# A change to a kernel

A Trainium2 kernel in Tile. Each change is traced through the code before it is run; then its result is given, and at the end why.

## The inputs

From the reference program:

~~~python
kernel_name = 'mk_decoder_preln_d4_seqx_r4_38baa7'
~~~

The reference program's inputs, by name, type and shape:

~~~text
x: float32 [16, 128, 256]
ctx_768: float32 [16, 128, 192]
L0_attn_Wq: float32 [256, 256]
L0_attn_bq: float32 [256]
L0_attn_Wk: float32 [256, 256]
L0_attn_bk: float32 [256]
L0_attn_Wv: float32 [256, 256]
L0_attn_bv: float32 [256]
L0_attn_Wo: float32 [256, 256]
L0_attn_bo: float32 [256]
L0_xattn_Wq: float32 [256, 256]
L0_xattn_bq: float32 [256]
L0_xattn_Wk: float32 [192, 256]
L0_xattn_bk: float32 [256]
L0_xattn_Wv: float32 [192, 256]
L0_xattn_bv: float32 [256]
L0_xattn_Wo: float32 [256, 256]
L0_xattn_bo: float32 [256]
L0_xattn_ln_gamma: float32 [256]
L0_xattn_ln_beta: float32 [256]
L0_ffn_Wr: float32 [256, 32]
L0_ffn_br: float32 [32]
L0_ffn_Wg_s: float32 [256, 128]
L0_ffn_bg_s: float32 [128]
L0_ffn_Wu_s: float32 [256, 128]
L0_ffn_bu_s: float32 [128]
L0_ffn_Wd_s: float32 [128, 256]
L0_ffn_bd_s: float32 [256]
L0_ffn_Wg: float32 [32, 256, 128]
L0_ffn_bg: float32 [32, 128]
L0_ffn_Wu: float32 [32, 256, 128]
L0_ffn_bu: float32 [32, 128]
L0_ffn_Wd: float32 [32, 128, 256]
L0_ffn_bd: float32 [32, 256]
L1_attn_W_q: float32 [256, 256]
L1_attn_W_k: float32 [256, 256]
L1_attn_W_v: float32 [256, 256]
L1_attn_W_o: float32 [256, 256]
L1_attn_centers: float32 [16, 64, 16]
L1_attn_log_scales: float32 [16, 64]
L1_attn_amplitudes: float32 [16, 64]
L1_xattn_Wq: float32 [256, 1024]
L1_xattn_Wk: float32 [192, 1024]
L1_xattn_Wv: float32 [192, 1024]
L1_xattn_Wo: float32 [1024, 256]
L1_xattn_bo: float32 [256]
L1_ffn_w_gate: float32 [1024, 256]
L1_ffn_w_up: float32 [1024, 256]
L1_ffn_w_down: float32 [256, 1024]
L2_attn_norm_w: float32 [256]
L2_attn_out_w_blk: float32 [256, 512]
L2_attn_out_b_blk: float32 [256]
L2_attn_f_in_w: float32 [1288, 256]
L2_attn_f_conv_w: float32 [768, 4]
L2_attn_f_conv_b: float32 [768]
L2_attn_f_dt_bias: float32 [8]
L2_attn_f_A_log: float32 [8]
L2_attn_f_D: float32 [8]
L2_attn_f_gnorm_w: float32 [512]
L2_attn_f_out_w: float32 [256, 512]
L2_attn_b_in_w: float32 [1288, 256]
L2_attn_b_conv_w: float32 [768, 4]
L2_attn_b_conv_b: float32 [768]
L2_attn_b_dt_bias: float32 [8]
L2_attn_b_A_log: float32 [8]
L2_attn_b_D: float32 [8]
L2_attn_b_gnorm_w: float32 [512]
L2_attn_b_out_w: float32 [256, 512]
L2_xattn_Wq: float32 [256, 512]
L2_xattn_Wk: float32 [192, 512]
L2_xattn_Wv: float32 [192, 512]
L2_xattn_Wout: float32 [512, 256]
L2_xattn_bout: float32 [256]
L2_ffn_Wg: float32 [256, 8]
L2_ffn_W1: float32 [8, 256, 512]
L2_ffn_W2: float32 [8, 512, 256]
L3_attn_proj_w: float32 [256, 256]
L3_attn_proj_b: float32 [256]
L3_attn_wq: float32 [16, 16, 16]
L3_attn_wk: float32 [16, 16, 16]
L3_xattn_Wq: float32 [256, 512]
L3_xattn_Wk: float32 [192, 512]
L3_xattn_Wv: float32 [192, 512]
L3_xattn_Wo: float32 [512, 256]
L3_xattn_bo: float32 [256]
L3_ffn_W_fc: float32 [1024, 256]
L3_ffn_b_fc: float32 [1024]
L3_ffn_A_fc: float32 [16, 256]
L3_ffn_B_fc: float32 [1024, 16]
L3_ffn_W_proj: float32 [256, 1024]
L3_ffn_b_proj: float32 [256]
L3_ffn_A_proj: float32 [16, 1024]
L3_ffn_B_proj: float32 [256, 16]
~~~

## The kernel

This version passes the check below. Parts that the changes do not touch are left out, as marked.

~~~python
from contextlib import ExitStack
import concourse.bass as bass
import concourse.tile as tile
from concourse import bass_isa, mybir
from concourse.masks import make_identity
from concourse._compat import with_exitstack
F = mybir.dt.float32
BF = mybir.dt.bfloat16
U32 = mybir.dt.uint32
AF = mybir.ActivationFunctionType
ALU = mybir.AluOpType
AX = mybir.AxisListType
PSUM = bass.MemoryType.PSUM
P = 128
B = 16
T = B * P
DM = 256
DC = 192
NG = 4
GB = B // NG
GT = GB * P
EPS = 1e-5
MAGIC = 12582912.0
NEG = -1.0e30
class Decoder:
# ... lines 26 to 31 left out
        self.hp = pool("hidden", 1)
# ... lines 33 to 42 left out
        self.col = const.tile([P, a["cols"].shape[1]], F, tag="cols", name="cols")
        nc.sync.dma_start(out=self.col, in_=a["cols"])
        self.ident = const.tile([P, P], F, tag="ident", name="ident")
        make_identity(nc, self.ident)
        self.identb = const.tile([P, P], BF, tag="identb", name="identb")
        nc.vector.tensor_copy(self.identb, self.ident)
        self.ones = const.tile([P, P], F, tag="ones", name="ones")
# ... lines 50 to 52 left out
        self.tri = {}
        for name, step, mult in (("up", 1, -1), ("low", -1, 1)):
# ... lines 55 to 74 left out
        self.ps = self.psum.enter_context(self.tc.tile_pool(name="psum", bufs=1, space=PSUM))
    def close_psum(self):
        self.psum.close()
    def b1(self, name="b1"):
        return self.ps.tile([P, 512], F, tag="b1", name=name, bufs=4)
    def b2(self, name="b2"):
        return self.ps.tile([P, 1024], F, tag="b2", name=name, bufs=2)
    def small(self, shape, name, dt=F, bufs=None):
        return self.sm.tile(shape, dt, tag=f"{name}_{'x'.join(map(str, shape))}", name=name, bufs=bufs)
# ... lines 84 to 90 left out
        return self.wp.tile(shape, F, tag="w8", name=name, bufs=7)
    def load_into(self, dst, key):
        src = self.a[key]
# ... lines 94 to 108 left out
    def row(self, key):
        r = self.wp.tile([1, DM], F, tag="row", name=key, bufs=6)
        self.nc.sync.dma_start(out=r, in_=self.a[key])
        return r
    def brow(self, wk, key):
        r = wk.tile([P, DM], F, tag=key, name=key)
        self.nc.sync.dma_start(out=r, in_=self.a[key].to_broadcast([P, DM]))
        return r
    def c(self, name):
        lo, n = COLS[name]
        return self.col[:, lo : lo + n]
    def b(self, name):
        lo, n = BCAST[name]
        return self.bc[:, lo : lo + n]
    def mm(self, out, pairs, bias=None):
        n = len(pairs)
        for i, (lhsT, rhs) in enumerate(pairs):
            self.nc.tensor.matmul(out, lhsT, rhs, start=i == 0, stop=i == n - 1 and bias is None)
        if bias is not None:
            self.nc.tensor.matmul(out, self.ones[0:1, 0 : out.shape[0]], bias, start=False, stop=True)
# ... lines 129 to 132 left out
    def transpose_group(self, src, dst, width=DM, shift=None):
# ... lines 134 to 141 left out
    def rsqrt(self, out, in_, scale=1.0):
        self.nc.scalar.activation(out, in_, AF.Sqrt, bias=self.eps[:, 0:1], scale=scale)
        self.nc.vector.reciprocal(out, out)
    def norm_tokens(self, src, dst, engine=None):
        nc = self.nc
        st = self.small([P, GB, 6], "bnst")
        mv = self.small([P, GB, 2], "bnmv")
        rs = self.small([P, GB], "rstd")
# ... lines 150 to 157 left out
    def layernorm(self, g, engine=None):
        h = self.hp.tile([P, GB, DM], F, tag="h", name="h", bufs=2)
        self.norm_tokens(self.x[g], h, engine)
        return h
    def hidden_T(self, h, shift=None):
        hT = self.hp.tile([P, 2, GT], F, tag="hT", name="hT", bufs=5)
        self.transpose_group(h, hT, shift=shift)
        return hT
    def add_x(self, g, t, ps):
        self.nc.vector.tensor_tensor(self.x[g][:, t, :], self.x[g][:, t, :], ps, ALU.add)
    def project_out(self, wk, c, wo, bias, done):
        nch = c.shape[1] // P
        cT = wk.tile([P, nch, P], F, tag="cT", name="cT", bufs=2)
        for k0 in range(0, nch, 4):
            k1 = min(nch, k0 + 4)
            ps = self.b1("ctr")
            for k in range(k0, k1):
                self.nc.tensor.transpose(ps[:, (k - k0) * P : (k - k0 + 1) * P], c[:, k * P : (k + 1) * P], self.ident)
            self.evac(cT[:, k0:k1, :].rearrange("p c n -> p (c n)"), ps[:, 0 : (k1 - k0) * P])
        po = self.b1("proj")[:, 0:DM]
        self.mm(po, [(cT[:, k, :], wo[:, k, :]) for k in range(nch)], bias)
        done(po)
# ... lines 180 to 188 left out
    def pinned(self, *a, **k):
        self.tc.keep_in_program_order(self.nc.tensor.matmul(*a, **k))
    def pinned_transpose(self, out, in_):
        self.tc.keep_in_program_order(self.nc.tensor.transpose(out, in_, self.ident))
# ... lines 193 to 197 left out
        ps = self.b1("v")[:, 0:DM]
# ... lines 199 to 206 left out
        tiles = [self.b1("s16") for _ in range(4)]
        for ps in tiles:
# ... lines 209 to 225 left out
        tiles = [self.b2("st16").rearrange("p (r h a q) -> p r h a q", r=2, h=2, a=2) for _ in range(2)]
# ... lines 227 to 251 left out
        for i, st in enumerate(tiles):
# ... lines 253 to 265 left out
        ps = self.b1("o16")
# ... lines 267 to 279 left out
        ps = self.b1("o16t")
# ... lines 281 to 290 left out
        ps = self.b1("ctr")[:, 0:DM]
# ... lines 292 to 296 left out
        ps = self.b1("proj")[:, 0:DM]
# ... lines 298 to 336 left out
    def l0_attn(self):
# ... lines 338 to 342 left out
        with self.tc.tile_pool(name="l0a", bufs=1) as wk:
# ... lines 344 to 359 left out
            def prologue(g):
                hT = self.hidden_T(self.layernorm(g))
# ... lines 362 to 366 left out
                for half in range(2):
                    cols = slice(half * P, (half + 1) * P)
# ... lines 369 to 391 left out
    def l0_xattn(self):
# ... lines 393 to 400 left out
        with self.tc.tile_pool(name="l0x", bufs=1) as wk:
            bq, bv, bo = (self.brow(wk, f"L0_xattn_{n}") for n in ("bq", "bv", "bo"))
            def prologue(g):
                kT = wk.tile([P, 2, GT], F, tag="kT", name="kT", bufs=2)
                sq = self.hp.tile([P, 2, GT], F, tag="hT", name="ksq", bufs=5)
# ... lines 406 to 420 left out
                hT = self.hidden_T(self.layernorm(g))
                qp = wk.tile([P, GB, DM], F, tag="qp", name="qp", bufs=2)
                n = self.small([P, GB], "l2n")
                junk = wk.tile([P, DM], BF, tag="junk", name="junk", bufs=1)
# ... lines 425 to 459 left out
    def l0_ffn(self):
# ... lines 461 to 477 left out
        with self.tc.tile_pool(name="l0f", bufs=1) as wk:
            hTs = []
            w_all = wk.tile([P, B * E + P], F, tag="w_all", name="w_all")
            nc.gpsimd.memset(w_all[:, B * E :], 0.0)
            for g in range(NG):
                hT = self.hidden_T(self.layernorm(g))
# ... lines 484 to 520 left out
            for e in range(-1, E):
# ... lines 522 to 524 left out
                for g in range(NG):
# ... lines 526 to 537 left out
                    for t in range(GB):
                        o = (g * GB + t) * E + e
                        xt = self.x[g][:, t, :]
                        nc.vector.scalar_tensor_tensor(xt, pd[:, t, :], w_all[:, o : o + 1], xt, ALU.mult, ALU.add)
    def l1_attn(self):
        nc = self.nc
        wq, wk_, wv, wo = self.load4(["L1_attn_W_q", "L1_attn_W_k", "L1_attn_W_v", "L1_attn_W_o"])
        cb = self.slot([P, 2, 512], "centers")
        nc.sync.dma_start(out=cb.rearrange("p a n -> p (a n)"), in_=self.a["L1_centers"])
        ob = self.slot([P, 2, 512], "log_scales")
        obf = ob.rearrange("p a n -> p (a n)")
        nc.sync.dma_start(out=obf, in_=self.a["L1_log_scales"].to_broadcast([P, 1024]))
        S = lambda t: slice(t * P, (t + 1) * P)
        R = lambda j: slice(32 * j, 32 * j + 32)
        with self.tc.tile_pool(name="l1a", bufs=1) as wk:
# ... lines 553 to 579 left out
            def prologue(g):
                hT = self.hidden_T(self.layernorm(g))
                res = []
                for name, w in (("kT", wk_), ("qT", wq)):
                    if name == "kT":
                        dst, d2 = (wk.tile([P, 2, GT], F, tag=n, name=n, bufs=2) for n in ("kT", "kT2"))
                    else:
                        dst, d2 = (self.hp.tile([P, 2, GT], F, tag="hT", name=n, bufs=5) for n in ("qT", "qT2"))
# ... lines 588 to 603 left out
            def queries(s, p):
                qT, qT2 = s[0][2:]
                cols = slice(p * 256, p * 256 + 256)
                tiles = [self.b2("yq").rearrange("p (r h n) -> p r h n", r=2, h=2) for _ in range(2)]
# ... lines 608 to 627 left out
            def keys(s, t):
                kT, kT2 = s[0][:2]
                tiles = [self.b2("yk").rearrange("p (r n) -> p r n", r=2) for _ in range(2)]
# ... lines 631 to 655 left out
            def combine(g, t, v, ka, qa):
# ... lines 657 to 671 left out
                tiles = [self.b1("num")[:, 0:256] for _ in range(2)]
                cols = slice((t % 2) * P, (t % 2) * P + P)
# ... lines 674 to 724 left out
    def xattn64(self, H, names, bias, tag):
# ... lines 726 to 730 left out
        R = lambda j: slice(64 * j, 64 * j + 64)
        S = lambda t: slice(t * P, (t + 1) * P)
        units = [(g, n, t) for g in range(NG) for n in range(H // 8) for t in range(GB)]
        with self.tc.tile_pool(name=tag, bufs=1) as wk:
            bo = self.brow(wk, bias)
            hTs = {}
            def prologue(g, n):
# ... lines 738 to 740 left out
                kb = self.hp.tile([P, 4, GT], BF, tag="hT", name="kb", bufs=5)
                qb = wk.tile([P, 4, GT], BF, tag="qb", name="qb", bufs=1)
                v = [wk.tile([P, 8, 64], F, tag="v64", name="v64", bufs=6) for _ in range(GB)]
                def both(tiles, full, part):
                    for ps, (l, r) in zip(tiles, full):
                        nc.tensor.matmul(ps, l, r, start=True, stop=False)
                    for ps, (l, r) in zip(tiles, part):
                        nc.tensor.matmul(ps, l, r, start=False, stop=True)
                for i in range(0, 4, 2):
                    tiles = [self.b1("kT") for _ in range(2)]
                    cols = [slice((4 * n + i + j) * P, (4 * n + i + j + 1) * P) for j in range(2)]
# ... lines 752 to 767 left out
                for t in range(0, GB, 2):
                    tiles = [self.b1("v64") for _ in range(2)]
                    tok = [slice(g * GT + (t + j) * P, g * GT + (t + j + 1) * P) for j in range(2)]
                    cols = slice(n * 512, (n + 1) * 512)
# ... lines 772 to 787 left out
            def scores(s, t):
                st = self.b2("st64").rearrange("p (j i q) -> p j i q", j=2, i=4)
# ... lines 790 to 817 left out
            def sums(e):
                ps = self.b1("d64")[:, 0:P]
                for j in range(2):
                    for i in range(4):
                        self.pinned(ps[32 * i : 32 * i + 32, :], pick[:, j, :], e[:, j, i, :], start=j == 0, stop=j == 1)
                r = wk.tile([P, P], F, tag="r64", name="r64", bufs=2)
                nc.vector.reciprocal(r, ps)
                return r
# ... lines 826 to 839 left out
            def project(g, n, t, cT):
                ps = self.b1("proj")[:, 0:DM]
                for i in range(4):
                    self.pinned(ps, cT[:, S(i)], wo[:, 4 * n + i, :], start=i == 0, stop=i == 3)
                self.add_x(g, t, ps)
# ... lines 845 to 848 left out
            for m in range(N + 2):
                if 0 < m <= N:
                    r = sums(es[m - 1])
                if m < N:
                    t = units[m][2]
                    st = scores(state[m // GB], t)
# ... lines 855 to 861 left out
                if m > 1:
                    project(*units[m - 2], cTs.pop(m - 2))
# ... lines 864 to 867 left out
    def quantized(self, src, out, unit, engine):
        nc = self.nc
        nt = src.shape[1]
        nc.vector.tensor_reduce(unit, src, AX.X, ALU.max, apply_absolute_value=True)
        nc.vector.tensor_scalar(unit, unit, 1e-5, 1.0 / 127.0, ALU.max, ALU.mult)
        q = self.small([P, nt], "qscale")
        nc.vector.reciprocal(q, unit)
        for t in range(nt):
            engine.tensor_scalar(out[:, t, :], src[:, t, :], q[:, t : t + 1], MAGIC, ALU.mult, ALU.add)
    def l1_ffn(self):
        nc = self.nc
        ws = [self.load(f"L1_ffn_{n}") for n in ("w_gate", "w_up", "w_down")]
        with self.tc.tile_pool(name="l1f", bufs=1) as wk:
# ... lines 881 to 885 left out
            for i, w in enumerate(ws):
                flat = w.rearrange("p c n -> p (c n)")
                p16 = self.small([P, 16], "p16")
                nc.vector.tensor_reduce(
                    p16, flat.rearrange("p (a n) -> p a n", a=16), AX.X, ALU.add, apply_absolute_value=True
                )
                nc.vector.tensor_reduce(part[:, i : i + 1], p16, AX.X, ALU.add)
            ps = self.b1("wsum")[:, 0:3]
            self.mm(ps, [(self.ones, part)])
            nc.vector.tensor_scalar(mean, ps, 1.0 / (1024 * DM), 1e-5, ALU.mult, ALU.max)
            nc.vector.reciprocal(wsc, mean)
            wb = []
            for i, w in enumerate(ws):
# ... lines 899 to 901 left out
                t = wk.tile(list(w.shape), BF, tag=f"wb{i}", name=f"wb{i}")
                nc.vector.tensor_scalar(t.rearrange("p c n -> p (c n)"), flat, -MAGIC, None, ALU.add)
                wb.append(t)
            wg, wu, wd = wb
            for g in range(NG):
                h = self.layernorm(g, nc.gpsimd)
                ds = self.small([P, GB], "ds")
                self.quantized(h, h, ds, nc.gpsimd)
                hT = wk.tile([P, 2, GT], BF, tag="hTb", name="hTb", bufs=2)
                self.transpose_group(h, hT, shift=-MAGIC)
                sg = self.small([P, 2, GB], "sg")
                for i in range(2):
                    nc.vector.tensor_scalar(sg[:, i, :], ds, mean[:, i : i + 1], None, ALU.mult)
                for t in range(GB):
                    y = wk.tile([P, 1, 1024], F, tag="gy", name="gy", bufs=3)
                    for n in range(2):
                        o = slice(n * 512, (n + 1) * 512)
                        ps = self.b2("gu")
                        for i, w in enumerate((wg, wu)):
                            self.mm(
                                ps[:, i * 512 : (i + 1) * 512], [(hT[:, k, t * P : (t + 1) * P], w[:, k, o]) for k in range(2)]
                            )
                        nc.scalar.activation(y[:, 0, o], ps[:, 0:512], AF.Silu, scale=sg[:, 0, t : t + 1])
                        up = wk.tile([P, 512], F, tag="up", name="up", bufs=2)
                        nc.scalar.activation(up, ps[:, 512:1024], AF.Copy, scale=sg[:, 1, t : t + 1])
                        nc.gpsimd.tensor_tensor(y[:, 0, o], y[:, 0, o], up, ALU.mult)
                    dy = self.small([P, 1], "dy")
                    self.quantized(y, y, dy, nc.vector)
                    nc.gpsimd.tensor_scalar(dy, dy, mean[:, 2:3], None, ALU.mult)
                    yT = wk.tile([P, 8, P], BF, tag="yT", name="yT", bufs=2)
                    for n in range(2):
                        ps = self.b1("ytr")
                        for k in range(4):
                            o = (4 * n + k) * P
                            nc.tensor.transpose(ps[:, k * P : (k + 1) * P], y[:, 0, o : o + P], self.ident)
                        nc.scalar.activation(
                            yT[:, 4 * n : 4 * n + 4, :].rearrange("p c n -> p (c n)"), ps, AF.Identity, bias=shift
                        )
                    po = self.b1("down")[:, 0:DM]
                    self.mm(po, [(yT[:, k, :], wd[:, k, :]) for k in range(8)])
                    xt = self.x[g][:, t, :]
                    nc.vector.scalar_tensor_tensor(xt, po, dy[:, 0:1], xt, ALU.mult, ALU.add)
    def l2_attn(self):
        nc = self.nc
        CH, NH = 768, 8
        dirs = ("f", "b")
        wz, wx, pw = {}, {}, {}
        for d in dirs:
            wz[d] = self.load(f"L2_{d}_wz")
            wx[d] = self.load(f"L2_{d}_wx")
        ow = self.slot([P, 2, 2, 512], "out_w")
# ... lines 953 to 959 stand in the diff
                    for k in range(2):
                        nc.vector.tensor_scalar(w[:, k, :], w[:, k, :], self.c("L2_norm_w")[:, k : k + 1], None, ALU.mult)
            pw = wk.tile([P, 2, 4, DM], F, tag="pw", name="pw")
            for i, d in enumerate(dirs):
                for c in range(4):
                    ps = self.b1("pw")[:, 0:DM]
                    self.mm(ps, [(ow[:, i, k, c * P : (c + 1) * P], wb[:, 2 * i + k, :]) for k in range(2)])
                    nc.vector.tensor_scalar(pw[:, i, c, :], ps, self.c(f"L2_{d}_gnorm")[:, c : c + 1], None, ALU.mult)
            na = wk.tile([P, 2, NH], F, tag="na", name="na")
# ... lines 969 to 1091 stand in the diff
        nc = self.nc
        E, CAP = 8, T // 8
        NB = B + E - 1
        I32 = mybir.dt.int32
        wg = self.wp.tile([P, 2, E], F, tag="wg2", name="wg2")
        self.load_into(wg, "L2_ffn_Wg")
        hs = self.tc.dram_tile([NB * P, DM], F, name="hs")
        ys = self.tc.dram_tile([NB * P, DM], F, name="ys")
        with self.tc.tile_pool(name="l2f", bufs=1) as wk:
            tile_ = lambda shape, name, dt=F, bufs=1: wk.tile(shape, dt, tag=name, name=name, bufs=bufs)
            zero = tile_([P, DM], "zero")
            nc.gpsimd.memset(zero, 0.0)
            for b in range(NB):
                nc.sync.dma_start(out=hs[b * P : (b + 1) * P, :], in_=zero)
            onesb = tile_([P, P], "onesb", BF)
            nc.gpsimd.memset(onesb, 1.0)
            upb = tile_([P, P], "upb", BF)
            nc.gpsimd.tensor_copy(upb, self.tri["up"])
            bits = tile_([P, 15, 3, E], "bits", I32)
            for i in range(15):
# ... lines 1112 to 1120 left out
            run = [tile_([P, 8 + B, E], f"run{i}", BF) for i in range(2)]
# ... lines 1122 to 1128 left out
            for g in range(NG):
                hg = h[:, g * GB : (g + 1) * GB, :]
                self.norm_tokens(self.x[g], hg)
                hT = self.hidden_T(hg)
                for t in range(GB):
                    o = (g * GB + t) * E
                    self.mm(logits[:, o : o + E], [(hT[:, k, t * P : (t + 1) * P], wg[:, k, :]) for k in range(2)])
            p3 = tile_([P, B, E], "p3")
            flat = lambda a: a.rearrange("p t e -> p (t e)")
            m = self.small([P, B], "m16")
            l3 = logits.rearrange("p (t e) -> p t e", e=E)
            nc.vector.tensor_reduce(m, l3, AX.X, ALU.max)
            bcast = lambda a: a.unsqueeze(2).to_broadcast([P, B, E])
            over_t = lambda a: a.unsqueeze(1).to_broadcast([P, B, E])
            nc.vector.tensor_tensor(p3, l3, bcast(m), ALU.subtract)
            nc.scalar.activation(flat(p3), flat(p3), AF.Exp)
            nc.vector.tensor_reduce(m, p3, AX.X, ALU.add)
            nc.vector.reciprocal(m, m)
            nc.vector.tensor_tensor(p3, p3, bcast(m), ALU.mult)
# ... lines 1148 to 1150 left out
            mask = tile_([P, 3, B, E], "mask", BF)
            count = tile_([P, 3, E], "count")
            step = tile_([P, E], "step", I32)
            for i in range(14, -1, -1):
                nc.vector.tensor_tensor(
                    cand, bits[:, i], thr.unsqueeze(1).to_broadcast([P, 3, E]), ALU.bitwise_or
                )
                nc.vector.tensor_tensor(
                    mask,
                    p3.unsqueeze(1).to_broadcast([P, 3, B, E]),
                    cand.bitcast(F).unsqueeze(2).to_broadcast([P, 3, B, E]),
# ... lines 1162 to 1164 left out
                self.mm(ps, [(onesb, mask.rearrange("p j t e -> p (j t e)"))])
                nc.vector.tensor_reduce(count, ps.rearrange("p (j t e) -> p j e t", j=3, e=E), AX.X, ALU.add)
                nc.vector.tensor_scalar(count, count, CAP - 0.5, float(1 << (2 * i)), ALU.is_ge, ALU.mult)
                with nc.allow_low_precision(reason="whole numbers of two bits"):
                    nc.vector.tensor_reduce(step, count.rearrange("p j e -> p e j"), AX.X, ALU.add)
                nc.vector.tensor_tensor(thr, thr, step, ALU.bitwise_or)
            thrf = over_t(thr.bitcast(F))
            def ranks(mask):
                nc.vector.tensor_copy(run[0][:, 8:, :], mask)
                for i, k in enumerate((1, 2, 4, 8)):
                    src, dst = run[i % 2], run[1 - i % 2]
                    nc.vector.tensor_tensor(dst[:, 8:, :], src[:, 8:, :], src[:, 8 - k : 8 + B - k, :], ALU.add)
                ps = self.b1("rank")
                self.mm(ps[:, 0 : B * E], [(upb, flat(mask)), (onesb, flat(run[0][:, 7 : 7 + B, :]))])
                self.mm(ps[:, B * E : (B + 1) * E], [(onesb, run[0][:, 7 + B, :])])
                return ps[:, 0 : B * E].rearrange("p (t e) -> p t e", e=E), ps[:, B * E : (B + 1) * E]
            above = tile_([P, B, E], "above", BF)
            equal = tile_([P, B, E], "equal", BF)
            nc.vector.tensor_tensor(above, p3, thrf, ALU.is_gt)
            nc.vector.tensor_tensor(equal, p3, thrf, ALU.is_equal)
            _, n = ranks(above)
            rest = self.small([P, E], "rest8")
            nc.vector.tensor_scalar(rest, n, -1.0, float(CAP), ALU.mult, ALU.add)
            rank, _ = ranks(equal)
# ... lines 1189 to 1214 left out
            for i, k in enumerate((1, 2, 4)):
                src, dst = ends[i % 2], ends[1 - i % 2]
# ... lines 1217 to 1246 left out
            hbs, hTs, ws, yTs = {}, {}, {}, {}
# ... lines 1248 to 1265 left out
            def tokens(b):
# ... lines 1267 to 1269 left out
                hTs[b] = wk.tile([P, 2, P], F, tag="hTs", name="hTs", bufs=3)
                nc.vector.tensor_copy(hTs[b].rearrange("p c n -> p (c n)"), ps)
            def first_product(b):
                ps = self.b1("h1")
                hT = hTs.pop(b)
# ... lines 1275 to 1305 left out
            for t in range(B):
# ... lines 1307 to 1310 left out
                xt = self.x[t // GB][:, t % GB, :]
                nc.vector.scalar_tensor_tensor(xt, back, gate[:, t : t + 1], xt, ALU.mult, ALU.add)
    def l3_attn(self):
        nc = self.nc
        pw = self.load("L3_proj_wT")
# ... lines 1316 to 1319 left out
        with self.tc.tile_pool(name="l3a", bufs=1) as wk:
# ... lines 1321 to 1335 left out
            for g in range(NG):
                hT = self.hidden_T(self.layernorm(g))
# ... lines 1338 to 1348 left out
            with self.tc.tile_pool(name="l3ps", bufs=1, space=PSUM) as pp:
                self.l3_units(wk, pp, wqk, pT, v, slot1, mts)
            self.open_psum()
    def l3_units(self, wk, pp, wqk, pT, v, slot1, mts):
# ... lines 1353 to 1356 left out
        def pinned(*a, **k):
            self.tc.keep_in_program_order(nc.tensor.matmul(*a, **k))
        def project(hg):
            half, o = hg // 2, (hg % 2) * P
            qT, kT = (self.slot([P, T], n) for n in ("qT", "kT"))
            qb, kb = (self.hp.tile([P, T], BF, tag="hT", name=n, bufs=5) for n in ("qb", "kb"))
            heads[hg] = qT, kT, qb, kb
            for g in range(NG):
                gs = slice(g * GT, (g + 1) * GT)
                ps = [one(n) for n in ("q", "k")]
                for i in range(2):
                    self.mm(ps[i], [(wqk[:, i, half, o : o + P], pT[half][:, gs])])
                nc.scalar.copy(qT[:, gs], ps[0])
                nc.scalar.activation(kT[:, gs], ps[1], AF.Identity, bias=slot1)
                nc.gpsimd.tensor_copy(qb[:, gs], qT[:, gs])
                nc.gpsimd.tensor_copy(kb[:, gs], kT[:, gs])
# ... lines 1373 to 1410 left out
        def finish(u, sb):
# ... lines 1412 to 1416 left out
            rs = self.small([P, GB, 4], "rsum")
# ... lines 1418 to 1422 left out
            xt = self.x[g][:, :, hg * 64 : (hg + 1) * 64]
            nc.gpsimd.tensor_tensor(xt, xt, c, ALU.add)
        mxs = maxima()
        for _ in range(32 + 8):
            next(mxs, None)
        before, done = None, None
# ... lines 1429 to 1435 left out
        for u in range(16):
# ... lines 1437 to 1439 left out
            for kt in range(B):
                ks = slice(kt * P, (kt + 1) * P)
                e = wk.tile([P, 4, GT], F, tag="e", name="e", bufs=3)
                for jj in (1, 0):
                    next(mxs, None)
                    ps = pp.tile([P, 2, GT], F, tag="st", name="st", bufs=2)
                    for i in range(2):
                        j = 2 * jj + i
                        pinned(ps[:, i, :], kT[r(j), ks], qT[r(j), gs], start=True, stop=True)
                    nc.scalar.activation(e[:, 2 * jj : 2 * jj + 2, :], ps, AF.Exp, scale=1.0 / 16.0)
# ... lines 1450 to 1454 left out
                if kt == 0:
                    acc = None
                if acc is None:
                    acc = pp.tile([P, GT], F, tag="acc", name="acc", bufs=1)
                before = u, kt, e, acc
# ... lines 1460 to 1462 left out
    def l3_ffn(self):
        nc = self.nc
        ws = [self.load("L3_W_fcT"), self.load("L3_W_projT")]
        bp = self.row("L3_ffn_b_proj")
        outv = self.out.rearrange("(g b s) d -> g s b d", b=GB, s=P)
        with self.tc.tile_pool(name="l3f", bufs=1) as wk:
# ... lines 1469 to 1473 left out
            for i, w in enumerate(ws):
                nc.vector.tensor_reduce(
                    mx[:, i : i + 1], w.rearrange("p c n -> p (c n)"), AX.X, ALU.max, apply_absolute_value=True
# ... lines 1477 to 1481 left out
            nc.vector.reciprocal(inv, sc)
            for i, (w, a, b) in enumerate(((ws[0], "A_fc", "BT_fc"), (ws[1], "A_proj", "BT_proj"))):
# ... lines 1484 to 1489 left out
                for c in range(w.shape[1]):
                    for o in range(0, width, step):
                        ps = self.b1("lora")[:, 0:step]
                        self.mm(ps, [(lora[a][:, c * P : (c + 1) * P], lora[b][:, o : o + step])])
                        wt = w[:, c, o : o + step]
                        nc.vector.scalar_tensor_tensor(wt, ps, 2.0, wt, ALU.mult, ALU.add)
            wf, wp = ws
            for g in range(NG):
                hT = self.hidden_T(self.layernorm(g))
                y = wk.tile([P, 8, GT], F, tag="y", name="y", bufs=2)
                for c in range(8):
                    ps = self.b1("fc")
                    self.mm(ps, [(wf[:, k, c * P : (c + 1) * P], hT[:, k, :]) for k in range(2)])
                    nc.scalar.activation(y[:, c, :], ps, AF.Gelu, bias=self.c("L3_b_fc")[:, c : c + 1])
                for t in range(GB):
                    po = self.b1("pr")[:, 0:DM]
                    self.mm(po, [(y[:, c, t * P : (t + 1) * P], wp[:, c, :]) for c in range(8)], bp)
                    self.add_x(g, t, po)
                nc.sync.dma_start(out=outv[g], in_=self.x[g])
LAYERS = [
    f"l{n}_{part}" for n in range(4) for part in ("attn", "xattn", "ffn")
]
@with_exitstack
def kernel_body(ctx: ExitStack, tc: tile.TileContext, a: dict, out: bass.AP):
# ... lines 1514 to 1516 left out
    d.close_psum()
COLS = {}
BCAST = {}
def _layout(inputs):
    import numpy as np
    i = {k: np.asarray(v) for k, v in inputs.items()}
    col = lambda v: v.reshape(-1, P).T
    conv = lambda w: w.reshape(6, P, 4).transpose(1, 0, 2).reshape(P, 24)
    cols = {
        "L0_attn_bq": col(i["L0_attn_bq"]),
        "L0_attn_bk": col(i["L0_attn_bk"]),
        "L0_xattn_bk": col(i["L0_xattn_bk"]),
        "L0_bg_s": col(i["L0_ffn_bg_s"]),
        "L0_bu_s": col(i["L0_ffn_bu_s"]),
        "L0_bg": i["L0_ffn_bg"].T,
        "L0_bu": i["L0_ffn_bu"].T,
        "L2_norm_w": col(i["L2_attn_norm_w"]),
        "L3_proj_b": col(i["L3_attn_proj_b"]),
        "L3_b_fc": col(i["L3_ffn_b_fc"]),
    }
# ... lines 1537 to 1542 stand in the diff
        "ln_gamma": i["L0_xattn_ln_gamma"],
        "ln_beta": i["L0_xattn_ln_beta"],
# ... lines 1545 to 1551 stand in the diff
        for name, v in parts.items():
            table[name] = (lo, v.shape[axis])
            lo += v.shape[axis]
    a = {
        "x": i["x"].reshape(T, DM),
        "ctxT": i["ctx_768"].reshape(T, DC).T,
        "cols": np.concatenate(list(cols.values()), 1),
        "bcast": np.concatenate(list(bcast.values()))[None],
    }
    for n in ("L0_attn_W", "L0_xattn_W"):
        for k in "qkvo":
            a[n + k] = i[n + k]
    for n in ("L0_attn_bv", "L0_attn_bo", "L0_xattn_bq", "L0_xattn_bv", "L0_xattn_bo", "L0_ffn_bd_s",
              "L1_xattn_bo", "L2_attn_out_b_blk", "L2_xattn_bout", "L3_attn_proj_b", "L3_xattn_bo", "L3_ffn_b_proj"):
        a[n] = i[n][None]
    for n in ("Wr", "Wg_s", "Wu_s", "Wd_s", "Wg", "Wu", "Wd", "bd"):
        a[f"L0_ffn_{n}"] = i[f"L0_ffn_{n}"]
    turned = lambda v: np.swapaxes(v.reshape(2, 4, 2, -1), 1, 2)
    a["L1_attn_W_q"], a["L1_attn_W_k"] = i["L1_attn_W_q"], i["L1_attn_W_k"]
    a["L1_attn_W_v"] = turned(i["L1_attn_W_v"].T).reshape(DM, DM).T
    a["L1_attn_W_o"] = turned(i["L1_attn_W_o"]).reshape(DM, DM)
    a["L1_amp"] = turned(i["L1_attn_amplitudes"]).reshape(4, 4, 64).swapaxes(0, 1).reshape(4, 256)
    cen = np.zeros((8, 16, 2, 8, 64), np.float32)
# ... lines 1575 to 1584 left out
    for d in "fb":
        wT = i[f"L2_attn_{d}_in_w"].T
        a[f"L2_{d}_wz"], a[f"L2_{d}_wx"] = wT[:, 0:512], wT[:, 512:]
    a["L2_wbT"] = i["L2_attn_out_w_blk"].T
    a["L3_proj_wT"] = i["L3_attn_proj_w"].T
    for n in ("wq", "wk"):
        w = np.zeros((2, 8, 16, 8, 32), np.float32)
# ... lines 1592 to 1596 left out
    for n in ("fc", "proj"):
        a[f"L3_A_{n}"] = i[f"L3_ffn_A_{n}"]
        a[f"L3_BT_{n}"] = i[f"L3_ffn_B_{n}"].T
    return {k: np.ascontiguousarray(v) for k, v in a.items()}
def kernel(**inputs):
# ... lines 1602 to 1605 left out
    for name, v in _layout(inputs).items():
        arrays[f"in_{name}_dram"] = v
        aps[name] = nc.dram_tensor(f"in_{name}_dram", v.shape, mybir.dt.from_np(v.dtype), kind="ExternalInput").ap()
    out = nc.dram_tensor("out_0_dram", (T, DM), F, kind="ExternalOutput").ap()
# ... lines 1610 to 1613 left out
~~~

## The check

Each version is built for the chip and then run in the instruction-level simulator with its race detector on. The run must end, and the outputs must be finite and agree with the reference within bounds. A version can fail by a data race, a semaphore race, a deadlock, NaN or inf, wrong values, a read of memory that it has not written, or a refusal by the build. The simulator fills memory that was never written with NaN and refuses most reads of bytes that still belong to an earlier tile. Tile gives a tile its slot at its first write; tiles of one tag take their slots in the order in which the code first writes them, while other ready work may be reordered; a deadlock over slots is found when the kernel is built.

## Change 1, to the kernel above

~~~diff
--- before.py
+++ after.py
@@ -953,7 +953,8 @@
         for i, d in enumerate(dirs):
             self.load_into(ow[:, i], f"L2_attn_{d}_out_w")
         wb = self.load("L2_wbT")
-        ob = self.row("L2_attn_out_b_blk")
+        S = lambda t: slice(t * P, (t + 1) * P)
+        R = lambda j: slice(32 * j, 32 * j + 32)
         with self.tc.tile_pool(name="l2a", bufs=1) as wk:
             for d in dirs:
                 for w in (wz[d], wx[d]):
@@ -969,123 +970,235 @@
             nc.scalar.activation(na.rearrange("p a h -> p (a h)"), self.b("L2_A_log"), AF.Exp)
             nc.vector.tensor_scalar(na, na, -1.0, None, ALU.mult)
             upto = {"f": self.tri["up"], "b": self.tri["low"]}
-            after = {}
-            for d, t in (("f", "low"), ("b", "up")):
-                after[d] = wk.tile([P, P], F, tag=f"after_{d}", name=f"after_{d}")
-                nc.vector.tensor_tensor(after[d], self.tri[t], self.ident, ALU.subtract)
+            m32 = wk.tile([P, 32], F, tag="m32", name="m32")
+            nc.vector.tensor_reduce(m32, self.ident.rearrange("p (t n) -> p n t", t=4), AX.X, ALU.add)
+            kind = wk.tile([P, 2], F, tag="kind", name="kind")
+            nc.vector.tensor_reduce(kind, m32[:, 0:16].rearrange("p (k n) -> p k n", k=2), AX.X, ALU.add)
+            each = wk.tile([P, NH], F, tag="each", name="each")
+            nc.vector.tensor_tensor(each, m32[:, 0:8], m32[:, 8:16], ALU.add)
+            da = self.hp.tile([P, 2, B, 32], F, tag="hT", name="da", bufs=5)
+            nc.gpsimd.memset(da, 0.0)
+            obr = self.brow(wk, "L2_attn_out_b_blk")
+            hTs = []
+            ps = self.b1("dt")[:, 0 : 2 * B * NH]
             for g in range(NG):
-                h = self.layernorm(g)
+                h = self.hp.tile([P, GB, DM], F, tag="h", name="h", bufs=2)
+                st = self.small([P, GB, 6], "bnst")
+                mv = self.small([P, GB, 2], "bnmv")
+                rs = self.small([P, GB], "rstd")
+                for t in range(GB):
+                    nc.vector.bn_stats(st[:, t, :], self.x[g][:, t, :])
+                    nc.vector.bn_aggr(mv[:, t, :], st[:, t, :])
+                self.rsqrt(rs, mv[:, :, 1])
+                for t in range(GB):
+                    nc.vector.tensor_scalar(
+                        h[:, t, :], self.x[g][:, t, :], mv[:, t, 0:1], rs[:, t : t + 1], ALU.subtract, ALU.mult
+                    )
+                ss = self.small([P, GB], "ss")
+                nc.vector.tensor_tensor(ss, mv[:, :, 1], rs, ALU.mult)
+                nc.vector.tensor_tensor(ss, ss, rs, ALU.mult)
+                self.rsqrt(ss, ss)
                 nc.gpsimd.tensor_tensor(self.x[g], self.x[g], h, ALU.add)
-                ss = self.small([P, GB], "ss")
-                junk = wk.tile([P, DM], F, tag="junk", name="junk", bufs=2)
-                for t in range(GB):
-                    nc.scalar.activation(junk, h[:, t, :], AF.Square, accum_out=ss[:, t : t + 1])
-                self.rsqrt(ss, ss, 1.0 / DM)
-                for t in range(GB):
-                    nc.vector.tensor_scalar(h[:, t, :], h[:, t, :], ss[:, t : t + 1], None, ALU.mult)
-                hT = self.hidden_T(h)
-                ps = self.b1("dt")[:, 0 : 2 * GB * NH]
+                nc.gpsimd.tensor_tensor(self.x[g], self.x[g], obr.unsqueeze(1).to_broadcast([P, GB, DM]), ALU.add)
+                for t in range(GB):
+                    nc.scalar.activation(h[:, t, :], h[:, t, :], AF.Copy, scale=ss[:, t : t + 1])
+                hTs.append(self.hidden_T(h))
                 for i, d in enumerate(dirs):
                     for t in range(GB):
-                        o = (i * GB + t) * NH
+                        o = (i * B + g * GB + t) * NH
                         self.mm(
-                            ps[:, o : o + NH], [(hT[:, k, t * P : (t + 1) * P], wx[d][:, k, CH : CH + NH]) for k in range(2)]
+                            ps[:, o : o + NH], [(hTs[g][:, k, S(t)], wx[d][:, k, CH : CH + NH]) for k in range(2)]
                         )
-                dt = wk.tile([P, 2, GB, NH], F, tag="dt", name="dt", bufs=2)
-                da = wk.tile([P, 2, GB, NH], F, tag="da", name="da", bufs=2)
-                e = self.small([P, 2 * GB * NH], "dte")
-                u = self.small([P, 2 * GB * NH], "dtu")
-                v = self.small([P, 2 * GB * NH], "dtv")
-                dtf = dt.rearrange("p a t h -> p (a t h)")
-                for i in range(2):
-                    o = slice(i * GB * NH, (i + 1) * GB * NH)
+            dt = wk.tile([P, 2, B, NH], F, tag="dt", name="dt")
+            e, u, v = (wk.tile([P, 2 * B * NH], F, tag=n, name=n, bufs=2) for n in ("sq", "sq", "cbm"))
+            dtf = dt.rearrange("p a t h -> p (a t h)")
+            for i in range(2):
+                nc.vector.tensor_tensor(
+                    dt[:, i],
+                    ps[:, i * B * NH : (i + 1) * B * NH].rearrange("p (t h) -> p t h", t=B),
+                    self.b("L2_dt_bias")[:, i * NH : (i + 1) * NH].unsqueeze(1).to_broadcast([P, B, NH]),
+                    ALU.add,
+                )
+            nc.scalar.activation(e, dtf, AF.Abs)
+            nc.scalar.activation(e, e, AF.Exp, scale=-1.0)
+            nc.vector.tensor_scalar(u, e, 1.0, None, ALU.add)
+            nc.vector.scalar_tensor_tensor(e, u, -1.0, e, ALU.add, ALU.subtract)
+            nc.vector.reciprocal(v, u)
+            nc.vector.tensor_tensor(e, e, v, ALU.mult)
+            nc.scalar.activation(u, u, AF.Ln)
+            nc.vector.tensor_tensor(u, u, e, ALU.subtract)
+            nc.vector.scalar_tensor_tensor(dtf, dtf, 0.0, u, ALU.max, ALU.add)
+            for i in range(2):
+                nc.vector.tensor_tensor(
+                    da[:, i, :, 0:NH], dt[:, i], na[:, i, :].unsqueeze(1).to_broadcast([P, B, NH]), ALU.mult
+                )
+                nc.vector.tensor_scalar(da[:, i, :, NH : 2 * NH], da[:, i, :, 0:NH], -1.0, None, ALU.mult)
+            def start(m):
+                return dict(
+                    xs=wk.tile([P, 6, GT], F, tag="xs", name="xs", bufs=2), z=wk.tile([P, 4, GT], F, tag="z", name="z", bufs=2)
+                )
+            def channels(m, u, chs):
+                g, i = divmod(m, 2)
+                d = dirs[i]
+                cw, cbias = self.c(f"L2_{d}_conv_w"), self.c(f"L2_{d}_conv_b")
+                for ch in chs:
+                    ps = self.b1("xBC")
+                    for k in range(2):
+                        self.pinned(ps, wx[d][:, k, ch * P : (ch + 1) * P], hTs[g][:, k, :], start=k == 0, stop=k == 1)
+                    x = u["xs"][:, ch, :]
+                    w = lambda k: cw[:, ch * 4 + k : ch * 4 + k + 1]
+                    nc.scalar.activation(x, ps, AF.Identity, scale=w(3), bias=cbias[:, ch : ch + 1])
+                    x3, p3 = (v.rearrange("p (t n) -> p t n", t=GB) for v in (x, ps))
+                    for n in range(1, 4):
+                        late, early = slice(n, P), slice(0, P - n)
+                        dst, src = (late, early) if d == "f" else (early, late)
+                        nc.vector.scalar_tensor_tensor(
+                            x3[:, :, dst], p3[:, :, src], w(3 - n), x3[:, :, dst], ALU.mult, ALU.add
+                        )
+                    nc.scalar.activation(x, x, AF.Silu)
+            def gates(m, u):
+                g, i = divmod(m, 2)
+                for c in range(4):
+                    ps = self.b1("z")
+                    for k in range(2):
+                        self.pinned(ps, wz[dirs[i]][:, k, S(c)], hTs[g][:, k, :], start=k == 0, stop=k == 1)
+                    nc.scalar.activation(u["z"][:, c, :], ps, AF.Silu)
+            def sums(m, u):
+                g, i = divmod(m, 2)
+                ps = self.b1("cs")[:, 0:P]
+                for t in range(GB):
+                    self.pinned(ps[R(t), :], da[:, i, g * GB + t, :], upto[dirs[i]], start=True, stop=True)
+                left = wk.tile([P, P], F, tag="left", name="left", bufs=2)
+                nc.vector.tensor_scalar(left, ps, kind[:, 1:2], kind[:, 0:1], ALU.mult, ALU.add)
+                cs = wk.tile([P, P], F, tag="cs", name="cs", bufs=2)
+                nc.vector.tensor_scalar(cs, ps, kind[:, 0:1], kind[:, 1:2], ALU.mult, ALU.add)
+                right = wk.tile([P, NH, P], F, tag="right", name="right", bufs=1)
+                nc.gpsimd.tensor_tensor(
+                    right,
+                    cs.unsqueeze(1).to_broadcast([P, NH, P]),
+                    each.unsqueeze(2).to_broadcast([P, NH, P]),
+                    ALU.mult,
+                )
+                u["left"], u["right"] = left, right
+            def decays(m, u, n):
+                tiles = [self.b2("seg").rearrange("p (t n) -> p t n", t=2) for _ in range(2)]
+                for t in range(GB):
+                    self.pinned(
+                        tiles[t // 2][:, t % 2, :],
+                        u["left"][R(t), :],
+                        u["right"][R(t), 4 * n : 4 * n + 4, :].rearrange("p h l -> p (h l)"),
+                        start=True,
+                        stop=True,
+                    )
+                ws = []
+                for ps in tiles:
+                    w = wk.tile([P, 2, 4, P], F, tag="w", name="w", bufs=2)
+                    nc.scalar.activation(w.rearrange("p t h l -> p t (h l)"), ps, AF.Exp)
+                    ws.append(w)
+                return ws
+            def products(m, u):
+                ps = self.b1("cb")
+                for t in range(GB):
+                    self.pinned(ps[:, S(t)], u["xs"][:, 4, S(t)], u["xs"][:, 5, S(t)], start=True, stop=True)
+                cb = wk.tile([P, GB, P], F, tag="cbm", name="cbm", bufs=2)
+                nc.vector.tensor_tensor(
+                    cb,
+                    ps.rearrange("p (t n) -> p t n", t=GB),
+                    upto[dirs[m % 2]].unsqueeze(1).to_broadcast([P, GB, P]),
+                    ALU.mult,
+                )
+                u["cb"] = cb
+            def by_token(m, u, n):
+                g, i = divmod(m, 2)
+                xd = self.hp.tile([P, GB, 4, 64], F, tag="h", name="xd", bufs=2)
+                for t0 in (0, 2):
+                    ps = self.b1("xtok").rearrange("p (t c n) -> p t c n", t=2, c=2)
+                    for t in range(2):
+                        for c in range(2):
+                            self.pinned_transpose(ps[:, t, c, :], u["xs"][:, 2 * n + c, S(t0 + t)])
                     nc.vector.tensor_tensor(
-                        dt[:, i],
-                        ps[:, o].rearrange("p (t h) -> p t h", t=GB),
-                        self.b("L2_dt_bias")[:, i * NH : (i + 1) * NH].unsqueeze(1).to_broadcast([P, GB, NH]),
-                        ALU.add,
+                        xd[:, t0 : t0 + 2],
+                        ps.rearrange("p t c (h d) -> p t (c h) d", h=2),
+                        dt[:, i, g * GB + t0 : g * GB + t0 + 2, 4 * n : 4 * n + 4].unsqueeze(3).to_broadcast([P, 2, 4, 64]),
+                        ALU.mult,
                     )
-                nc.scalar.activation(e, dtf, AF.Abs)
-                nc.scalar.activation(e, e, AF.Exp, scale=-1.0)
-                nc.vector.tensor_scalar(u, e, 1.0, None, ALU.add)
-                nc.vector.scalar_tensor_tensor(e, u, -1.0, e, ALU.add, ALU.subtract)
-                nc.vector.reciprocal(v, u)
-                nc.vector.tensor_tensor(e, e, v, ALU.mult)
-                nc.scalar.activation(u, u, AF.Ln)
-                nc.vector.tensor_tensor(u, u, e, ALU.subtract)
-                nc.vector.scalar_tensor_tensor(dtf, dtf, 0.0, u, ALU.max, ALU.add)
-                for i in range(2):
-                    nc.vector.tensor_tensor(
-                        da[:, i], dt[:, i], na[:, i, :].unsqueeze(1).to_broadcast([P, GB, NH]), ALU.mult
-                    )
-                for i, d in enumerate(dirs):
-                    self.mamba(wk, g, i, d, hT, wz[d], wx[d], dt[:, i], da[:, i], upto[d], after[d], pw[:, i], ob if i == 0 else None)
-    def mamba(self, wk, g, i, d, hT, wz, wx, dt, da, upto, after, pw, bias):
-        nc = self.nc
-        NH = 8
-        xs = wk.tile([P, 6, GT], F, tag="xs", name="xs", bufs=1)
-        cw, cbias = self.c(f"L2_{d}_conv_w"), self.c(f"L2_{d}_conv_b")
-        for ch in range(6):
-            ps = self.b1("xBC")
-            self.mm(ps, [(wx[:, k, ch * P : (ch + 1) * P], hT[:, k, :]) for k in range(2)])
-            xc = wk.tile([P, GB, P + 3], F, tag="xc", name="xc", bufs=2)
-            lo = 3 if d == "f" else 0
-            nc.gpsimd.memset(xc[:, :, 0:3] if d == "f" else xc[:, :, P : P + 3], 0.0)
-            nc.scalar.copy(xc[:, :, lo : lo + P], ps.rearrange("p (t n) -> p t n", t=GB))
-            acc = wk.tile([P, GB, P], F, tag="acc", name="acc", bufs=2)
-            for k in range(4):
-                o = k if d == "f" else 3 - k
-                w = cw[:, ch * 4 + k : ch * 4 + k + 1]
-                if k == 0:
-                    nc.vector.tensor_scalar(acc, xc[:, :, o : o + P], w, cbias[:, ch : ch + 1], ALU.mult, ALU.add)
-                else:
-                    nc.vector.scalar_tensor_tensor(acc, xc[:, :, o : o + P], w, acc, ALU.mult, ALU.add)
-            nc.scalar.activation(xs[:, ch, :], acc.rearrange("p t n -> p (t n)"), AF.Silu)
-        z = wk.tile([P, GB, 512], F, tag="z", name="z", bufs=1)
-        for t in range(GB):
-            ps = self.b1("z")
-            self.mm(ps, [(hT[:, k, t * P : (t + 1) * P], wz[:, k, :]) for k in range(2)])
-            nc.scalar.activation(z[:, t, :], ps, AF.Silu)
-        ss = self.small([P, GB], "yss")
-        for t in range(GB):
-            s = slice(t * P, (t + 1) * P)
-            ps = self.b1("cb")[:, 0:P]
-            self.mm(ps, [(xs[:, 4, s], xs[:, 5, s])])
-            cbm = wk.tile([P, P], F, tag="cbm", name="cbm", bufs=2)
-            nc.vector.tensor_tensor(cbm, ps, upto, ALU.mult)
-            rd = wk.tile([P, NH, P], F, tag="rd", name="rd", bufs=1)
-            nc.gpsimd.tensor_tensor(
-                rd, upto.unsqueeze(1).to_broadcast([P, NH, P]), da[:, t, :].unsqueeze(2).to_broadcast([P, NH, P]), ALU.mult
-            )
-            seg = self.b2("seg")
-            for n in range(2):
-                self.mm(
-                    seg[:, n * 512 : (n + 1) * 512], [(after, rd[:, 4 * n : 4 * n + 4, :].rearrange("p h l -> p (h l)"))]
-                )
-            w = wk.tile([P, NH, P], F, tag="w", name="w", bufs=2)
-            nc.scalar.activation(w.rearrange("p h l -> p (h l)"), seg, AF.Exp)
-            nc.vector.tensor_tensor(w, w, cbm.unsqueeze(1).to_broadcast([P, NH, P]), ALU.mult)
-            px = self.b1("xtok")
-            for c in range(4):
-                nc.tensor.transpose(px[:, c * P : (c + 1) * P], xs[:, c, s], self.ident)
-            xt = wk.tile([P, NH, 64], F, tag="xt", name="xt", bufs=2)
-            nc.scalar.copy(xt.rearrange("p h d -> p (h d)"), px)
-            xd = wk.tile([P, NH, 64], F, tag="xd", name="xd", bufs=2)
-            nc.gpsimd.tensor_tensor(xd, xt, dt[:, t, :].unsqueeze(2).to_broadcast([P, NH, 64]), ALU.mult)
-            nc.gpsimd.tensor_tensor(
-                xt, xt, self.b("L2_D")[:, i * NH : (i + 1) * NH].unsqueeze(2).to_broadcast([P, NH, 64]), ALU.mult
-            )
-            py = self.b1("y")
-            for h in range(NH):
-                self.mm(py[:, h * 64 : (h + 1) * 64], [(w[:, h, :], xd[:, h, :])])
-            xtf = xt.rearrange("p h d -> p (h d)")
-            nc.vector.tensor_tensor(xtf, xtf, py, ALU.add)
-            nc.vector.tensor_tensor(z[:, t, :], xtf, z[:, t, :], ALU.mult)
-            nc.scalar.activation(xtf, z[:, t, :], AF.Square, accum_out=ss[:, t : t + 1])
-        self.rsqrt(ss, ss, 1.0 / 512)
-        for t in range(GB):
-            nc.vector.tensor_scalar(z[:, t, :], z[:, t, :], ss[:, t : t + 1], None, ALU.mult)
-            self.project_out(wk, z[:, t, :], pw, bias, lambda ps: self.add_x(g, t, ps))
+                return xd
+            def weigh(u, ws):
+                for i, w in enumerate(ws):
+                    for t in range(2):
+                        nc.vector.scalar_tensor_tensor(
+                            w[:, t],
+                            w[:, t],
+                            1.0,
+                            u["cb"][:, 2 * i + t, :].unsqueeze(1).to_broadcast([P, 4, P]),
+                            ALU.min,
+                            ALU.mult,
+                        )
+            def outputs(m, u, n, ws, xd):
+                D = self.c(f"L2_{dirs[m % 2]}_D")
+                for c in range(2):
+                    ps = self.b1("y")
+                    for t in range(GB):
+                        for j in range(2):
+                            self.pinned(
+                                ps[64 * j : 64 * j + 64, S(t)],
+                                xd[:, t, 2 * c + j, :],
+                                ws[t // 2][:, t % 2, 2 * c + j, :],
+                                start=t == 0,
+                                stop=t == GB - 1,
+                            )
+                    x, z = u["xs"][:, 2 * n + c, :], u["z"][:, 2 * n + c, :]
+                    nc.vector.scalar_tensor_tensor(x, x, D[:, 2 * n + c : 2 * n + c + 1], ps, ALU.mult, ALU.add)
+                    nc.vector.tensor_tensor(z, x, z, ALU.mult)
+            def lengths(m, u):
+                ps = self.b1("ss")[:, 0:P]
+                for c in range(4):
+                    sq = wk.tile([P, GT], F, tag="sq", name="sq", bufs=2)
+                    nc.scalar.activation(sq, u["z"][:, c, :], AF.Square)
+                    for t in range(GB):
+                        self.pinned(ps[R(t), :], self.ones[:, 0:32], sq[:, S(t)], start=c == 0, stop=c == 3)
+                s = wk.tile([P, P], F, tag="ssb", name="ssb", bufs=1)
+                nc.vector.tensor_copy(s, ps)
+                ps = self.b1("sst")[:, 0:P]
+                self.pinned_transpose(ps, s)
+                rs = self.small([P, GB], "yss")
+                self.rsqrt(rs, ps.rearrange("p (t n) -> p t n", t=GB)[:, :, 0], 1.0 / 512)
+                u["rs"] = rs
+            def project(m, u):
+                g, i = divmod(m, 2)
+                for t in range(GB):
+                    ps = self.b1("proj")[:, 0:DM]
+                    for c in range(4):
+                        self.pinned(ps, u["z"][:, c, S(t)], pw[:, i, c, :], start=c == 0, stop=c == 3)
+                    x = self.x[g][:, t, :]
+                    nc.vector.scalar_tensor_tensor(x, ps, u["rs"][:, t : t + 1], x, ALU.mult, ALU.add)
+            M = 2 * NG
+            us = {0: start(0)}
+            sums(0, us[0])
+            channels(0, us[0], (4, 5, 0, 1, 2, 3))
+            gates(0, us[0])
+            for m in range(M):
+                u = us[m]
+                for n in range(2):
+                    ws = decays(m, u, n)
+                    if n == 0:
+                        products(m, u)
+                    xd = by_token(m, u, n)
+                    weigh(u, ws)
+                    if n == 0:
+                        if m + 1 < M:
+                            us[m + 1] = start(m + 1)
+                            channels(m + 1, us[m + 1], (4, 5, 0))
+                        if m:
+                            lengths(m - 1, us[m - 1])
+                            project(m - 1, us[m - 1])
+                    elif m + 1 < M:
+                        sums(m + 1, us[m + 1])
+                        channels(m + 1, us[m + 1], (1, 2, 3))
+                        gates(m + 1, us[m + 1])
+                    outputs(m, u, n, ws, xd)
+            lengths(M - 1, us[M - 1])
+            project(M - 1, us[M - 1])
     def l2_xattn(self):
         self.xattn64(8, [f"L2_xattn_{n}" for n in ("Wq", "Wk", "Wv", "Wout")], "L2_xattn_bout", "l2x")
     def l2_ffn(self):
@@ -1537,6 +1650,7 @@
     for d in "fb":
         cols[f"L2_{d}_conv_w"] = conv(i[f"L2_attn_{d}_conv_w"])
         cols[f"L2_{d}_conv_b"] = col(i[f"L2_attn_{d}_conv_b"])
+        cols[f"L2_{d}_D"] = col(np.repeat(i[f"L2_attn_{d}_D"], 64))
         cols[f"L2_{d}_gnorm"] = col(i[f"L2_attn_{d}_gnorm_w"])
     both = lambda n: np.concatenate([i[f"L2_attn_f_{n}"], i[f"L2_attn_b_{n}"]])
     bcast = {
@@ -1545,7 +1659,6 @@
         "L0_br": i["L0_ffn_br"],
         "L2_dt_bias": both("dt_bias"),
         "L2_A_log": both("A_log"),
-        "L2_D": both("D"),
     }
     for table, parts, axis in ((COLS, cols, 1), (BCAST, bcast, 0)):
         lo = 0
~~~

### Trace

1. The diff by hunk.
- The bias `ob` row becomes `obr`, a [P,256] broadcast tile; lambdas `S` and `R` appear.
- `after` goes; `m32`, `kind`, `each` and `da` (tag `hT`, zeroed) come.
- The group loop inlines the layer norm, adds `obr`, keeps four `hTs`, and fills one `dt` PSUM bank for all groups.
- The softplus runs once over 256 columns, in tags `sq`, `sq`, `cbm`.
- `mamba` becomes `start`, `channels`, `gates`, `sums`, `decays`, `products`, `by_token`, `weigh`, `outputs`, `lengths`, `project` and a loop over eight (group, direction) units.
- `L2_D` moves from BCAST to per-direction columns.

2. Selectors. `m32[p,n]` sums the identity over p = 32t+n, so it is 1 where p%32 == n. `kind[:,0]` marks rows 0-7 of each quadrant and `kind[:,1]` rows 8-15. `each[p,h]` is 1 at rows h and 8+h. All three are written on VectorE before use.

3. Decay algebra. `sums` puts da^T·upto into `ps[R(t), :]`: rows 0-7 hold the cumulative sum cs, rows 8-15 hold -cs (from the `-1.0` line), and rows 16-31 are 0 through `nc.gpsimd.memset(da, 0.0)`. `left` = ps·kind1 + kind0 gives 1 in rows 0-7 and -cs in rows 8-15. `cs` gives cs, then 1. The product for head h is cs[l] - cs[s]. The removed code summed da over s<k<=l, the same value for forward l>=s; the backward direction mirrors it. Is row 16-31 harmful? Both factors there are 0.

4. Can the exponential overflow? For l<s the difference is positive and may be large, where the removed form gave 0. An inf may therefore appear in `w`. `weigh` does `ALU.min` with 1.0 first and then multiplies by `cb`, which was masked by `upto`: min(inf,1)·0 = 0. No inf·0 is formed and the matmul sees finite weights. For the kept half the exponent is at most 0 apart from rounding, so the min loses nothing. The check names finite outputs; the intermediate inf is a small remaining risk.

5. PSUM bits and banks. `decays`: t=0..3 are four row tiles of K=32, writing `tiles[t // 2][:, t % 2, :]`, four distinct banks. The Trainium skill's PSUM page says that different row tiles may not share a bank at once; they do not here. `sums` and `lengths` use K=128 with one output quadrant per t, so each start clears only its own quadrant.
`outputs`: for j=0, t=0 starts and clears the bank's bits in two quadrants; t=1,2,3 have start False on other columns, find clear bits and overwrite. j=1 owns the other two quadrants. This needs t=0 first, and `self.pinned` holds the order. `products` starts every t, and each column block is a single matmul, so clearing bits loses no sum.

6. The `dt` bank: 32 two-matmul groups in 256 columns, each run by `self.mm`, unpinned. Could a second group's start land between the first group's k=0 and k=1? Both write one PSUM tile in one bank, and same-bank TensorE accesses keep queue order under bank-level dependencies, so program order is kept. The bank is held through three `hidden_T` calls, those after its first write, leaving three `b1` slots.

7. Slots. Tag `hT` has 5: `da` plus four `hTs`, each 4 KiB (2·16·32·4 and 2·512·4). Nothing else takes that tag inside l2_attn.
Tag `h`: two `h` at a time, then `xd`, also 4 KiB; `xd` of n=0 is last read by `outputs` before n=1 ends.
Tag `xs`, 2: in trip m=1, `channels(2, ...)` first writes the slot of unit 0, whose last reader, `outputs(0, n=1)`, was issued in trip 0.
Tag `z`, 2: unit 2 is first written in `gates` at trip 1, n=1, while unit 0 was last read by `project(0)` at trip 1, n=0.
Tag `w`, 2: both are read by `outputs` before the next `decays`.
`right`, 1: `sums(m+1)` follows `decays(m, 1)`. Last trip m=7: no `start`; `lengths(7)` and `project(7)` close.
Tag `sq`: e and u take two 1 KiB views; the later `sq` comes after their last reader. Pinned PE order and first-write order agree, so no cycle shows.

8. Convolution. Removed forward: out[l] = sum w_k·x[l+k-3]. New: `w(3)` without shift, then for n=1..3 `w(3 - n)` with dst [n:128], src [0:128-n]. Edges receive nothing, matching zero padding. Backward: the removed offset 3-k reads x[l+3-k]; new dst [0:128-n], src [n:128]. Equal. One PSUM input per VectorE instruction.

9. Heads and layout. `by_token` merges (c h): head 2c+j within half n lies at partition 64j of channel block 2n+c, the place `outputs` writes. `D` is repeated 64 times per head and turned to [128,4], which agrees. `x` is overwritten in place after its transposes have read it. `lengths` leaves each token's sum in every row of its quadrant; the transpose and column 0 of each 32 give [token, t], scaled by 1/512. `project` applies that scale after the product, which commutes.

10. Norm and bias. Previously the mean of h² was taken with Square; now var·rs² is the same number. `x += h` reads h before the `AF.Copy` rescale, and Tile orders that write after the read. The bias is added once per group, as `bias if i == 0` did. `obr` is loaded before use. GpSimd operands (`right`, `x`, `da`) are all in SBUF.

11. Space. New large tags: xs 24, z 16, w 8, right 4, cbm 4, sq 4, about 64 KiB with the rest. The removed body held about 56 KiB. The growth is near 8 KiB; lines with the other pools are left out, so no total can be formed.

12. Weighing. No fault follows from the printed lines. The riskiest new access is the unmasked exponential, closed by `ALU.min` before the masked `cb`; next come the start flags in `outputs`, closed by the pinned order and the per-quadrant clearing. The residue is SBUF space and an inf on the way. The forecast is that the check is met.

Verdict before the run: it passes the check (chance of passing: 80 in 100).

### Result

The version produced NaN or inf.

~~~text
NonfiniteError: dt.float32@seg_12408_set:[[1024, 128], [1, 1024]]_acted has 65024 nonfinite elements, 49.609375%
~~~

## Trying a fix

Step 4 found this fault and left it as a risk: the refused tensor is Exp of `seg`. 65024 is eight blocks (two `t`, four heads) of 128·127/2 = 8128, the strictly masked half, and 49.609375% of 131072. `ALU.min` in `weigh` comes too late; `decays` must clamp exponents at 0 before Exp.

~~~diff
--- before.py
+++ after.py
@@ -1094,5 +1094,7 @@
                 for ps in tiles:
                     w = wk.tile([P, 2, 4, P], F, tag="w", name="w", bufs=2)
-                    nc.scalar.activation(w.rearrange("p t h l -> p t (h l)"), ps, AF.Exp)
+                    wf = w.rearrange("p t h l -> p t (h l)")
+                    nc.vector.tensor_scalar(wf, ps, 0.0, None, ALU.min)
+                    nc.scalar.activation(wf, wf, AF.Exp)
                     ws.append(w)
                 return ws
~~~

Every argument of Exp is now at most 0, so the result lies between 0 and 1. Kept entries have no positive exponent except by rounding, and masked ones still meet the zeros of `cb`. The clamp writes the existing `w` tile, so no SBUF or PSUM is added. What remains is rounding where two large cumulative sums cancel, which a wrong-values message would show, and any later fault that this stop hid. Passing is likely. Chance of passing: 82 in 100.

The patched version passed the check.

The run confirms that clamping before Exp ends the overflow; the reading of 65024 as the strictly masked half stays an inference from the count. It cures the fault that the check reports; it was not run on a chip. It gives up nothing of the change, but adds one VectorE pass over each `seg` tile and leaves `ALU.min` in `weigh` redundant apart from rounding in Exp. The printed code shows no other place to mend.

## Why change 1 failed

The rule that decides comes from the message: the result of an activation is itself tested for finiteness. The removed `rd`/`after` product protected these lines, because its exponent was 0 on the discarded side.

On a chip, harm is unlikely: an inf limited to 1.0 and multiplied by a masked 0 should give 0. The objection is therefore likely the checker's only.

The trace in hindsight. Step 4 went wrong. It found the positive exponent and the inf, then closed it with "min(inf,1)·0 = 0" and "The check names finite outputs". Step 12 again called the exponential "closed by `ALU.min`" and kept the inf as a residue. This took only the final outputs to be tested; the check also lists "NaN or inf" among the ways to fail, without limiting it to the outputs. Step 4 rightly said that the exponent may be large, but it called the risk small without working out the size: a cumulative decay over up to 127 tokens sits in the exponent, so under 1 per token is enough to overflow at the far corner. The algebra of steps 2, 3, 8 and 9 holds, and the patched version passed with it unchanged. No second fault showed.

To carry over. When a masked decay is rewritten as a difference of cumulative sums, check the exponent on the discarded side before the exponential; a clamp or mask after it does not help where intermediates are tested for finiteness.
